# A change to a kernel

A Trainium2 kernel in raw Bass. Each change is traced through the code before it is run; then its result is given, and at the end why.

## The inputs

From the reference program:

~~~python
kernel_name = 'mk_seq_preln_d4_jaxref_r8_fb8ea1'
~~~

The reference program's inputs, by name, type and shape:

~~~text
L0_attn_x: float32 [4, 1024, 128]
L0_attn_W_Q: float32 [128, 128]
L0_attn_W_K: float32 [128, 128]
L0_attn_W_V: float32 [128, 128]
L0_attn_W_O: float32 [128, 128]
L0_ffn_w_gate: float32 [128, 8]
L0_ffn_w_expert: float32 [128, 128]
L0_ffn_b_expert: float32 [128]
L1_attn_qkv_w: float32 [3072, 128]
L1_attn_z_w: float32 [1024, 128]
L1_attn_b_w: float32 [8, 128]
L1_attn_a_w: float32 [8, 128]
L1_attn_conv_w: float32 [3072, 1, 4]
L1_attn_dt_bias: float32 [8]
L1_attn_A_log: float32 [8]
L1_attn_norm_w: float32 [128]
L1_attn_out_w: float32 [128, 1024]
L1_ffn_Wqkv: float32 [6, 128, 3072]
L1_ffn_q_scale: float32 [6, 64]
L1_ffn_k_scale: float32 [6, 64]
L1_ffn_Wo: float32 [6, 1024, 128]
L1_ffn_ln_g: float32 [6, 128]
L1_ffn_ln_b: float32 [6, 128]
L1_ffn_W1: float32 [6, 128, 682]
L1_ffn_b1: float32 [6, 682]
L1_ffn_W2: float32 [6, 341, 128]
L1_ffn_b2: float32 [6, 128]
L2_ffn_gate_w: float32 [8, 128]
L2_ffn_w1: float32 [8, 256, 128]
L2_ffn_w2: float32 [8, 128, 256]
L2_ffn_w3: float32 [8, 256, 128]
L3_attn_Wq: float32 [128, 128]
L3_attn_Wk: float32 [128, 128]
L3_attn_Wv: float32 [128, 128]
L3_attn_Wb: float32 [128, 4]
L3_attn_conv_q_w: float32 [128, 4]
L3_attn_conv_k_w: float32 [128, 4]
L3_attn_conv_v_w: float32 [128, 4]
L3_attn_local_w: float32 [128, 7]
L3_attn_mid_w: float32 [128, 25]
L3_attn_r_w1: float32 [184, 368]
L3_attn_r_b1: float32 [368]
L3_attn_r_w2: float32 [368, 16]
L3_attn_r_b2: float32 [16]
L3_attn_mix_w: float32 [4, 32]
L3_attn_onorm_w: float32 [32]
L3_attn_Wo: float32 [128, 128]
L3_ffn_router_w: float32 [8, 128]
L3_ffn_router_b: float32 [8]
L3_ffn_expert_w: float32 [8, 128, 128]
L3_ffn_expert_b: float32 [8, 128]
~~~

## The kernel

This version passes the check below. Parts that the changes do not touch are left out, as marked.

~~~python
from contextlib import ExitStack
import numpy as np
import concourse.bass as bass
from concourse import mybir
F32 = mybir.dt.float32
U32 = mybir.dt.uint32
ACT = mybir.ActivationFunctionType
ALU = mybir.AluOpType
AX = mybir.AxisListType
ds = bass.ds
P = 128
BATCH = 4
BLOCKS = 8
TILES = BATCH * BLOCKS
# ... lines 15 to 26 left out
    def sb(self, name, shape, dt=F32):
        return self.ctx.enter_context(self.nc.sbuf_tensor(f"{self.name}_{name}", shape, dt))
# ... lines 29 to 71 left out
def layernorm_stage(nc, X, XN, XNT, c):
    NGROUPS = TILES // LN_GROUP
    with Stage(nc, f"ln{nc.next_id()}") as st:
# ... lines 75 to 79 left out
        with nc.Block(no_gpsimd_drain=True) as block:
            @block.vector
            def _(v):
                def measure(g):
# ... lines 84 to 91 left out
                    r = slice(g * LN_GROUP, (g + 1) * LN_GROUP)
                    v.tensor_scalar(var[:, r], mv[:, r, 1], LN_EPS, None, ALU.add).then_inc(s["var_ready"], 1)
                def normalize(g):
                    r = slice(g * LN_GROUP, (g + 1) * LN_GROUP)
                    v.wait_ge(s["std_ready"], g + 1)
                    v.reciprocal(rstd[:, r], std[:, r]).then_inc(s["rstd_done"], 1)
                    v.wait_ge(s["rstd_done"], g + 1)
                    for i in range(g * LN_GROUP, (g + 1) * LN_GROUP):
                        last = v.tensor_scalar(XN[:, i, :], X[:, i, :], mv[:, i, 0:1], rstd[:, i:i + 1],
                                               ALU.subtract, ALU.mult)
                        if i % G == G - 1:
                            last.then_inc(s["xn_ready"], 1)
                measure(0)
                for g in range(1, NGROUPS):
                    measure(g)
                    normalize(g - 1)
                normalize(NGROUPS - 1)
                v.wait_ge(s["xn_ready"], TILES // G)
            @block.scalar
            def _(a):
                for g in range(NGROUPS):
                    r = slice(g * LN_GROUP, (g + 1) * LN_GROUP)
                    a.wait_ge(s["var_ready"], g + 1)
                    a.activation(std[:, r], var[:, r], ACT.Sqrt).then_inc(s["std_ready"], 1)
                for n in range(TILES // G):
                    a.wait_ge(s["turned_ready"], n + 1)
                    a.activation(XNT[:, n * G * P:(n + 1) * G * P], turned[:, n % 4, :],
                                 ACT.Copy).then_inc(s["xnt_done"], 1)
                a.wait_ge(s["xnt_done"], TILES // G)
            @block.tensor
            def _(pe):
                for n in range(TILES // G):
                    pe.wait_ge(s["xn_ready"], n + 1)
                    if n >= 4:
                        pe.wait_ge(s["xnt_done"], n - 3)
                    for j in range(G):
                        last = pe.transpose(turned[:, n % 4, j * P:(j + 1) * P], XN[:, n * G + j, :], c.ident)
                    last.then_inc(s["turned_ready"], 1)
        st.end_step()
def load_turned(nc, name, pairs, c):
    with Stage(nc, name) as st:
        raw = st.sb("raw", [P, len(pairs), P])
        turned = st.ps("turned", (P, 4, 512))
        s = st.sems("loaded turned_ready copied")
        with nc.Block(no_gpsimd_drain=True) as block:
            @block.sync
            def _(sp):
                for n, (dst, src) in enumerate(pairs):
                    a, b = src.shape
                    sp.dma_start(raw[0:a, n, 0:b], src).then_inc(s["loaded"], 16)
            @block.tensor
            def _(pe):
                pe.wait_ge(s["loaded"], 16 * len(pairs))
                for n, (dst, src) in enumerate(pairs):
                    a, b = src.shape
                    if n >= 4:
                        pe.wait_ge(s["copied"], n - 3)
                    pe.transpose(turned[0:b, n % 4, 0:a], raw[0:a, n, 0:b], c.ident[0:a, 0:a]).then_inc(s["turned_ready"], 1)
            @block.vector
            def _(v):
                for n, (dst, src) in enumerate(pairs):
                    a, b = src.shape
                    v.wait_ge(s["turned_ready"], n + 1)
                    v.tensor_copy(dst, turned[0:b, n % 4, 0:a]).then_inc(s["copied"], 1)
                v.wait_ge(s["copied"], len(pairs))
        st.end_step()
HEADS0 = 16
# ... lines 159 to 168 stand in the diff
ROUNDS0 = len(SCORE_ROUNDS)
DIAGONAL = [kb // 4 == k for k, kb, _ in WEIGH_ROUNDS]
CHUNK_END = (3, ROUNDS0 - 1)
class HeadPlan:
    def __init__(self):
        self.slot, self.ring = {}, {}
        self.slot_a, self.slot_v, self.ring_a, self.ring_v = [], [], [], []
        for n in range(4):
            self.add_slot(("qkv", 0, n), "av")
        self.add_slot(("q", 0), "a")
        self.add_slot(("k", 0), "a")
        for s in range(SETS + 2):
            for r in range(ROUNDS0):
                for half in range(2):
                    if s < SETS:
                        self.add_slot(("score", s, r, half), "v")
                    if 1 <= s <= SETS:
                        for j in WEIGH_HEADS[half]:
                            self.add_ring(("weigh", s - 1, r, j), "a")
                if s % NGRP == NGRP - 1 and s + 1 < SETS and 1 <= r <= 4:
                    self.add_slot(("qkv", s // NGRP + 1, r - 1), "av")
                if s + 1 < SETS and r == 9:
                    self.add_slot(("q", s + 1), "a")
                    self.add_slot(("k", s + 1), "a")
                if s < SETS and r == 7:
                    self.add_ring(("q2", s, 0), "a")
                if 1 <= s <= SETS and r == 1:
                    self.add_ring(("q2", s - 1, 1), "a")
                if 1 <= s <= SETS and r == 6:
                    self.add_ring(("o", s - 1, 0), "v")
                if s >= 2 and r == 2:
                    self.add_ring(("o", s - 2, 1), "v")
                if s >= 2 and (s - 2) % NGRP == NGRP - 1:
                    if r == 5:
                        self.add_ring(("ot", (s - 2) // NGRP, 0), "a")
                        self.add_ring(("ot", (s - 2) // NGRP, 1), "a")
                    if r == 9:
                        self.add_ring(("out", (s - 2) // NGRP, 0), "v")
                        self.add_ring(("out", (s - 2) // NGRP, 1), "v")
    def add_slot(self, key, readers):
        self.slot[key] = len(self.slot_a)
        self.slot_a.append((self.slot_a[-1] if self.slot_a else 0) + ("a" in readers))
        self.slot_v.append((self.slot_v[-1] if self.slot_v else 0) + ("v" in readers))
    def add_ring(self, key, reader):
        self.ring[key] = len(self.ring_a)
        self.ring_a.append((self.ring_a[-1] if self.ring_a else 0) + (reader == "a"))
        self.ring_v.append((self.ring_v[-1] if self.ring_v else 0) + (reader == "v"))
    def ring_read_a(self, key):
        return self.ring_a[self.ring[key]]
    def ring_read_v(self, key):
        return self.ring_v[self.ring[key]]
    def slot_read_a(self, key):
        return self.slot_a[self.slot[key]]
# ... lines 222 to 235 stand in the diff
            s = st.sems("loaded q_zeroed zeroed")
            with nc.Block(no_gpsimd_drain=True) as block:
                @block.sync
                def _(sp):
                    sp.dma_start(slopes[:], alibi).then_inc(s["loaded"], 16)
                @block.gpsimd
# ... lines 242 to 258 stand in the diff
                    v.wait_ge(s["zeroed"], 2)
            st.end_step()
        with Stage(nc, "a0h") as st:
            causal_heads(nc, st, X, XNT, c, WT, WOT, Qtok, Ktok, Vaug, pv)
def causal_heads(nc, st, X, XNT, c, WT, WOT, Qtok, Ktok, Vaug, pv):
    plan = HeadPlan()
    QT = st.sb("QT", [P, 2, SEQ])
    KT = st.sb("KT", [P, 3, SEQ])
    QT2 = st.sb("QT2", [P, 2, 512])
    E = st.sb("E", [P, 3, HG, 512])
    part = st.sb("part", [P, 2, 2, HG])
    O = st.sb("O", [P, 2, BLOCKS, P])
    sums = st.sb("sums", [P, 2, 512])
    rsum = st.sb("rsum", [P, 4, HG])
    OT = st.sb("OT", [P, 2, 512])
# ... lines 274 to 280 stand in the diff
    def ring_of(key):
        return ring[:, plan.ring[key] % 3, :]
    def heads_of(g, j0, n):
        return slice(g * HG + j0, g * HG + j0 + n)
    with nc.Block(no_gpsimd_drain=True) as block:
        @block.tensor
        def _(pe):
            def take_slot(key):
                i = plan.slot[key]
                if i >= 2:
                    if plan.slot_a[i - 2]:
                        pe.wait_ge(s["slot_a"], plan.slot_a[i - 2])
                    if plan.slot_v[i - 2]:
                        pe.wait_ge(s["slot_v"], plan.slot_v[i - 2])
                return slot_of(key)
            def take_ring(key):
                i = plan.ring[key]
                if i >= 3:
                    if plan.ring_a[i - 3]:
                        pe.wait_ge(s["ring_a"], plan.ring_a[i - 3])
                    if plan.ring_v[i - 3]:
                        pe.wait_ge(s["ring_v"], plan.ring_v[i - 3])
                return ring_of(key)
            def project(b, n):
                o = take_slot(("qkv", b, n))
                for k in range(2):
                    at = (b * BLOCKS + 2 * n + k) * P
                    last = pe.matmul(o[:, k, 0:3 * P], XNT[:, at:at + P], WT[:].rearrange("p w n -> p (w n)"),
                                     start=True, stop=True)
                last.then_inc(s["slot_full"], 1)
            def turn(n, tok, key):
                o = take_slot(key)
                for t in range(BLOCKS):
                    last = pe.transpose(o[:, t // 4, t % 4 * P:(t % 4 + 1) * P],
                                        tok[:, t, heads_of(n % NGRP, 0, HG), :].rearrange("p h r -> p (h r)"), c.ident)
# ... lines 316 to 332 stand in the diff
            def again(n, r, half):
# ... lines 334 to 340 stand in the diff
                k, kb, w = WEIGH_ROUNDS[r]
                m = n * ROUNDS0 + r
                pe.wait_ge(s["ring_a"], plan.ring_read_a(("weigh", n, r, WEIGH_HEADS[1][1])))
                if DIAGONAL[r]:
                    pe.wait_ge(s["diagonal"], n * sum(DIAGONAL) + sum(DIAGONAL[:r + 1]))
# ... lines 346 to 352 stand in the diff
            def turn_shifted(n, k):
                o = take_ring(("q2", n, k))
                if k == 0:
                    pe.wait_ge(s["slot_v"], plan.slot_read_v(("score", n, 3, 1)))
                else:
                    pe.wait_ge(s["max_done"], n + 1)
                for t in range(4):
                    last = pe.transpose(o[:, t * P:(t + 1) * P],
                                        Qtok[:, n // NGRP % 2, 4 * k + t, heads_of(n % NGRP, 0, HG), :]
                                        .rearrange("p h r -> p (h r)"), c.ident)
                last.then_inc(s["ring_full"], 1)
            def turn_sums(n, k):
                o = take_ring(("o", n, k))
                pe.wait_ge(s["sums_out"], 2 * n + k + 1)
                for t in range(4):
                    last = pe.transpose(o[:, t * P:(t + 1) * P], sums[:, k, t * P:(t + 1) * P], c.ident)
                last.then_inc(s["ring_full"], 1)
            def turn_mixed(b, k):
                o = take_ring(("ot", b, k))
                pe.wait_ge(s["ring_v"], plan.ring_read_v(("o", b * NGRP + NGRP - 1, k)))
                for t in range(4):
                    last = pe.transpose(o[:, t * P:(t + 1) * P], O[:, b % 2, 4 * k + t, :], c.ident)
                last.then_inc(s["ring_full"], 1)
            def output(b, k):
                o = take_ring(("out", b, k))
                pe.wait_ge(s["ring_a"], plan.ring_read_a(("ot", b, k)))
                for t in range(4):
                    last = pe.matmul(o[:, t * P:(t + 1) * P], OT[:, k, t * P:(t + 1) * P], WOT[:], start=True, stop=True)
                last.then_inc(s["ring_full"], 1)
            for n in range(4):
                project(0, n)
            turn_set(0)
            for n in range(SETS + 2):
                if n < SETS:
                    pe.wait_ge(s["slot_a"], plan.slot_read_a(("k", n)))
                for r in range(ROUNDS0):
                    if 1 <= n <= SETS and r in (0, 4):
                        pe.wait_ge(s["ring_a"], plan.ring_read_a(("q2", n - 1, r // 4)))
                    for half in range(2):
                        if n < SETS:
                            score(n, r, half)
                        if 1 <= n <= SETS:
                            again(n - 1, r, half)
                    if r == 0 and n >= 2:
                        weigh(n - 2, ROUNDS0 - 1)
                    if r >= 1 and 1 <= n <= SETS:
                        weigh(n - 1, r - 1)
                    if n % NGRP == NGRP - 1 and n + 1 < SETS and 1 <= r <= 4:
                        project(n // NGRP + 1, r - 1)
                    if n + 1 < SETS and r == 9:
                        turn_set(n + 1)
                    if n < SETS and r == 7:
                        turn_shifted(n, 0)
                    if 1 <= n <= SETS and r == 1:
                        turn_shifted(n - 1, 1)
                    if 1 <= n <= SETS and r == 6:
                        turn_sums(n - 1, 0)
                    if n >= 2 and r == 2:
                        turn_sums(n - 2, 1)
                    if n >= 2 and (n - 2) % NGRP == NGRP - 1:
                        if r == 5:
                            turn_mixed((n - 2) // NGRP, 0)
                            turn_mixed((n - 2) // NGRP, 1)
                        if r == 9:
                            output((n - 2) // NGRP, 0)
                            output((n - 2) // NGRP, 1)
        @block.scalar
        def _(a):
# ... lines 421 to 427 stand in the diff
                last.then_inc(s["slot_a"], 1)
            def keep(key, to):
                a.wait_ge(s["slot_full"], plan.slot[key] + 1)
                a.activation(to, slot_of(key).rearrange("p k n -> p (k n)"), ACT.Copy).then_inc(s["slot_a"], 1)
            def keep_set(n):
                keep(("q", n), QT[:, n % 2, :])
                keep(("k", n), KT[:, n % 3, :])
            def exps(n, r):
                k, kb, w = WEIGH_ROUNDS[r]
                m = n * ROUNDS0 + r
                if m >= 3:
                    a.wait_ge(s["weighed"], m - 2)
                for half in range(2):
                    for j in WEIGH_HEADS[half]:
                        key = ("weigh", n, r, j)
                        a.wait_ge(s["ring_full"], plan.ring[key] + 1)
                        a.activation(E[:, m % 3, j, 0:w], ring_of(key)[:, 0:w], ACT.Exp).then_inc(s["ring_a"], 1)
            def take_sums(n, k):
                a.wait_ge(s["weighed"], n * ROUNDS0 + CHUNK_END[k] + 1)
                a.activation(sums[:, k, :], pv[:], ACT.Copy).then_inc(s["sums_out"], 1)
            def keep_ring(key, to):
                a.wait_ge(s["ring_full"], plan.ring[key] + 1)
                a.activation(to, ring_of(key), ACT.Copy).then_inc(s["ring_a"], 1)
            for n in range(4):
                split(0, n)
            keep_set(0)
            for n in range(SETS + 2):
                for r in range(ROUNDS0):
                    if 1 <= n <= SETS:
                        exps(n - 1, r)
                    if n >= 2 and r == 0:
                        take_sums(n - 2, 1)
                    if 1 <= n <= SETS and r == CHUNK_END[0] + 1:
                        take_sums(n - 1, 0)
                    if n % NGRP == NGRP - 1 and n + 1 < SETS and 1 <= r <= 4:
                        split(n // NGRP + 1, r - 1)
                    if n + 1 < SETS and r == 9:
                        keep_set(n + 1)
                    if n < SETS and r == 7:
                        keep_ring(("q2", n, 0), QT2[:, 0, :])
                    if 1 <= n <= SETS and r == 1:
                        keep_ring(("q2", n - 1, 1), QT2[:, 1, :])
                    if n >= 2 and (n - 2) % NGRP == NGRP - 1 and r == 5:
                        keep_ring(("ot", (n - 2) // NGRP, 0), OT[:, 0, :])
                        keep_ring(("ot", (n - 2) // NGRP, 1), OT[:, 1, :])
        @block.gpsimd
        def _(g):
            for n in range(SETS):
                for r in range(ROUNDS0):
# ... lines 477 to 482 stand in the diff
        @block.vector
        def _(v):
            mask = c.neg_upper.unsqueeze(1).broadcast_to([P, 2, P])
            count = {"masked": 0, "rsum": 0}
# ... lines 487 to 493 stand in the diff
            def row_max(n, r):
                t, k, w = SCORE_ROUNDS[r]
                if k == t // 4:
                    for half in range(2):
                        key = ("score", n, r, half)
                        v.wait_ge(s["slot_full"], plan.slot[key] + 1)
                        diag = slot_of(key)[:, :, w - P:w]
                        v.tensor_tensor(diag, diag, mask, ALU.add).then_inc(s["masked"], 1)
                        count["masked"] += 1
                for half in range(2):
                    key = ("score", n, r, half)
                    hs = heads_of(n % NGRP, 2 * half, 2)
                    to = Qtok[:, n // NGRP % 2, t, hs, MAX_ROW] if t < 4 else part[:, t % 2, k, 2 * half:2 * half + 2]
                    if k == t // 4:
                        v.wait_ge(s["masked"], count["masked"] - 1 + half)
                    else:
                        v.wait_ge(s["slot_full"], plan.slot[key] + 1)
                    last = v.tensor_reduce(to, slot_of(key)[:, :, 0:w], AX.X, ALU.max, negate=True)
                    last.then_inc(s["slot_v"], 1)
                if k == 1:
                    v.wait_ge(s["slot_v"], plan.slot_read_v(key))
                    last = v.tensor_tensor(Qtok[:, n // NGRP % 2, t, heads_of(n % NGRP, 0, HG), MAX_ROW],
                                           part[:, t % 2, 0, :], part[:, t % 2, 1, :], ALU.min)
                    if t == BLOCKS - 1:
                        last.then_inc(s["max_done"], 1)
            def normalize(n, k):
                key = ("o", n, k)
                v.wait_ge(s["ring_full"], plan.ring[key] + 1)
                o = ring_of(key).rearrange("p (t h d) -> p t h d", t=4, h=HG)
                count["rsum"] += 1
                v.reciprocal(rsum[:], o[:, :, :, HD0]).then_inc(s["rsum_done"], 1)
                v.wait_ge(s["rsum_done"], count["rsum"])
                g = n % NGRP
                v.tensor_tensor(O[:, n // NGRP % 2, 4 * k:4 * k + 4, g * HG * HD0:(g + 1) * HG * HD0]
                                .rearrange("p t (h d) -> p t h d", d=HD0), o[:, :, :, 0:HD0],
                                rsum[:].unsqueeze(3).broadcast_to([P, 4, HG, HD0]), ALU.mult).then_inc(s["ring_v"], 1)
            def add_output(b, k):
                key = ("out", b, k)
                v.wait_ge(s["ring_full"], plan.ring[key] + 1)
                mine = X[:, b * BLOCKS + 4 * k:b * BLOCKS + 4 * k + 4, :]
                v.tensor_tensor(mine, ring_of(key).rearrange("p (t d) -> p t d", t=4), mine,
                                ALU.add).then_inc(s["ring_v"], 1)
            for n in range(4):
                split(0, n)
            for n in range(SETS + 2):
                for r in range(ROUNDS0):
                    if n < SETS:
                        row_max(n, r)
                    if n % NGRP == NGRP - 1 and n + 1 < SETS and 1 <= r <= 4:
                        split(n // NGRP + 1, r - 1)
                    if 1 <= n <= SETS and r == 6:
                        normalize(n - 1, 0)
                    if n >= 2 and r == 2:
                        normalize(n - 2, 1)
                    if n >= 2 and (n - 2) % NGRP == NGRP - 1 and r == 9:
                        add_output((n - 2) // NGRP, 0)
                        add_output((n - 2) // NGRP, 1)
            v.wait_ge(s["ring_v"], plan.ring_read_v(("out", BATCH - 1, 1)))
    st.end_step()
EXPERTS = 8
CAPACITY = 100
def l0_ffn_stage(nc, X, XNT, c, w_gate, w_expert, b_expert):
# ... lines 556 to 651 left out
def l1_gates_stage(nc, XNT, c, a_b_wT, dt_row, alog_row, g_all, beta_all):
    H = HEADS1
# ... lines 654 to 714 left out
def l1_attention_stage(nc, X, XNT, c, d):
    H = HEADS1
    xnt4 = XNT[:].rearrange("p (b s) -> p b s", b=BATCH)
    with Stage(nc, "a1") as outer:
# ... lines 719 to 722 left out
        rows = outer.sb("rows", [1, 2 * H + P])
        norm_w = outer.sb("norm_w", [P, 1, P])
        masks = outer.sb("masks", [P, len(LEVELS), P])
        with Stage(nc, "a1c") as st:
            pn = st.ps("pn", (P, P))
            s = st.sems("loaded row_ready done")
            with nc.Block(no_gpsimd_drain=True) as block:
                @block.sync
                def _(sp):
                    sp.dma_start(rows[:, 0:H], d["L1_attn_dt_bias"].rearrange("(a d) -> a d", a=1)).then_inc(s["loaded"], 16)
                    sp.dma_start(rows[:, H:2 * H], d["L1_attn_A_log"].rearrange("(a d) -> a d", a=1)).then_inc(s["loaded"], 16)
                    sp.dma_start(rows[:, 2 * H:], d["L1_attn_norm_w"].rearrange("(a d) -> a d", a=1)).then_inc(s["loaded"], 16)
# ... lines 735 to 737 left out
                def _(pe):
                    pe.wait_ge(s["loaded"], 64)
                    pe.matmul(pn[:], c.ones[0:1, :], rows[:, 2 * H:], start=True, stop=True).then_inc(s["row_ready"], 1)
# ... lines 741 to 746 left out
        l1_gates_stage(nc, XNT, c, abT, rows[:, 0:H], rows[:, H:2 * H], g_all, beta_all)
# ... lines 748 to 786 left out
def delta_chunk_steps(nc, st, X, xnt4, c, wT, taps, S, hist, gh, bh, masks, norm_w):
# ... lines 788 to 804 left out
    def pipeline_step(block, k, chained, prepare=None, recur=None):
        @block.tensor
        def _(pe):
# ... lines 808 to 832 left out
            if prepare is not None:
# ... lines 834 to 836 left out
                for n, m in enumerate((c.upto, c.after, c.ones)):
# ... lines 838 to 903 left out
        def _(a):
# ... lines 905 to 912 left out
            if prepare is not None:
# ... lines 914 to 916 left out
                for at, n in enumerate((1, 0, 2)):
# ... lines 918 to 1105 left out
def l1_ffn_stage(nc, X, padded, XNT, c, d):
    Y = padded[:, 1:TILES + 1, :]
    with Stage(nc, "w") as outer:
# ... lines 1109 to 1132 left out
        with nc.Fori(0, DEPTH) as l:
            with Stage(nc, "wl") as st:
# ... lines 1135 to 1137 left out
                with nc.Block(no_gpsimd_drain=True) as block:
                    @block.sync
                    def _(sp):
# ... lines 1141 to 1148 left out
                        for n, (k0, k1) in enumerate(PIECES):
# ... lines 1150 to 1187 left out
def window_attention_steps(nc, st, Y, XNT, c, scaled, band, has_prev, shifts, wqkv, wo):
    H = HEADSW
# ... lines 1190 to 1221 left out
    def pipeline_step(block, k, u, project=None, score=None, attend=None):
        w = 1 - u
        @block.gpsimd
        def _(g):
# ... lines 1226 to 1238 left out
            if project is not None:
                for n, done in enumerate(("q_rot", "k_sum")):
# ... lines 1241 to 1324 left out
        def _(pe):
# ... lines 1326 to 1340 left out
            def turn(n, first, done):
                for i in range(H // 2):
                    last = pe.transpose(front[:, first + i // 4, (i % 4) * P:(i % 4 + 1) * P],
                                        rot[:, n, 2 * i:2 * i + 2, :].rearrange("p h d -> p (h d)"), c.ident)
                last.then_inc(s[done], 1)
# ... lines 1346 to 1408 left out
            if project is not None:
# ... lines 1410 to 1412 left out
                turn(0, 2, "qT_ps")
# ... lines 1414 to 1419 left out
            if project is not None:
                pe.wait_ge(s["k_rot"], k + 1)
                pe.wait_ge(s["v_ready"], k + 1)
                turn(1, 0, "kT_ps")
# ... lines 1424 to 1535 left out
def geglu_steps(nc, st, Y, c, shifts, w1, w2, b1, b2, gb):
# ... lines 1537 to 1548 left out
    with nc.Fori(0, BATCH) as b:
# ... lines 1550 to 1555 left out
        with nc.Fori(0, BLOCKS // G) as i:
            with nc.Block(no_gpsimd_drain=True) as block:
                mine = Y[:, ds(b * BLOCKS + i * G, G), :]
                @block.scalar
                def _(a):
# ... lines 1561 to 1563 left out
                    for n, (k0, k1) in enumerate(PIECES):
# ... lines 1565 to 1568 left out
                def _(pe):
# ... lines 1570 to 1579 left out
                    for n, (k0, k1) in enumerate(PIECES):
# ... lines 1581 to 1587 left out
                    for j in range(G):
                        for n, (k0, k1) in enumerate(PIECES):
# ... lines 1590 to 1594 left out
                def _(v):
# ... lines 1596 to 1615 left out
                    for n, (k0, k1) in enumerate(PIECES):
# ... lines 1617 to 1626 left out
def l2_attention_stage(nc, X, XN, XNT, c):
    with Stage(nc, "a2") as st:
# ... lines 1629 to 1642 left out
        with nc.Fori(0, BATCH) as b:
            with nc.Block(no_gpsimd_drain=True) as block:
# ... lines 1645 to 1655 left out
                def _(g):
                    g.memset(xv[:, :, P:P + 1], 1.0)
                    g.tensor_copy(xv[:, :, 0:P], XN[:, ds(b * BLOCKS, BLOCKS), :]).then_inc(s["xv_ready"], 1)
# ... lines 1659 to 1716 left out
def l2_ffn_stage(nc, X, XNT, c, gate_w, w1, w2, w3):
    with Stage(nc, "f2") as outer:
# ... lines 1719 to 1722 left out
        for n, pairs in enumerate((
# ... lines 1724 to 1875 left out
def l3_paths_stage(nc, outer, XNT, c, d, outs):
# ... lines 1877 to 1888 left out
    with Stage(nc, "a3w") as st:
        s = st.sems("loaded")
        with nc.Block(no_gpsimd_drain=True) as block:
            @block.sync
            def _(sp):
                loads = [(proj[:, n, :], d[f"L3_attn_W{w}"]) for n, w in enumerate("qkv")]
                loads += [(taps[:, n, :], d[f"L3_attn_conv_{w}_w"]) for n, w in enumerate("qkv")]
# ... lines 1896 to 1907 left out
    with nc.Fori(0, BATCH) as b:
        with Stage(nc, "a3p") as st:
            rawp = st.ps("rawp", (P, 3, SEQ))
            s = st.sems("raw_ready raw_copied conv_ready th_ready silu_ready done chain")
            with nc.Block(no_gpsimd_drain=True) as block:
# ... lines 1913 to 1930 left out
                def _(v):
# ... lines 1932 to 1944 left out
                    for n, dst in enumerate((qk[:, 0, :], qk[:, 1, :], vh[:, MID - 1:])):
# ... lines 1946 to 1955 left out
def l3_chunk_steps(nc, st, XNT, c, b, wb, masks, qk, vh, lm, S, outs):
# ... lines 1957 to 1959 left out
    xs, q, k0, kn, kn_tok, q2, k2, R, u = (st.sb(n, [P, P]) for n in
                                           ("xs", "q", "k0", "kn", "kn_tok", "q2", "k2", "R", "u"))
# ... lines 1962 to 1966 left out
    small, tok, ups, sps = (st.ps(n, four) for n in ("small", "tok", "ups", "sps"))
# ... lines 1968 to 1972 left out
    def head(h):
        return slice(h * HD3, (h + 1) * HD3)
    with nc.Fori(0, BLOCKS) as ch:
        with nc.Block(no_gpsimd_drain=True) as block:
# ... lines 1977 to 1987 left out
            def _(a):
                a.wait_ge(s["q_ready"], 1)
                a.activation(k2[:], k0[:], ACT.Square)
                a.activation(q2[:], q[:], ACT.Square).then_inc(s["sq_ready"], 1)
# ... lines 1992 to 1996 left out
                a.activation(kn[:], tok[:, 3, :], ACT.Copy).then_inc(s["kn_ready"], 1)
# ... lines 1998 to 2003 left out
            def _(pe):
# ... lines 2005 to 2009 left out
                pe.transpose(tok[:, 0, :], k0[:], c.ident)
# ... lines 2011 to 2014 left out
                pe.matmul(small[:, 0, 0:HEADS3], q2[:], c.head_blocks[:, 0:P:HD3], start=True, stop=True)
# ... lines 2016 to 2018 left out
                pe.transpose(tok[:, 3, :], kn_tok[:], c.ident).then_inc(s["kn_ps"], 1)
# ... lines 2020 to 2049 left out
            def _(v):
# ... lines 2051 to 2063 left out
                v.tensor_tensor(kn_tok[:].rearrange("p (h d) -> p h d", h=HEADS3),
                                tok[:, 0, :].rearrange("p (h d) -> p h d", h=HEADS3),
# ... lines 2066 to 2099 left out
def l3_router_stage(nc, outer, X, XNT, c, d, outs):
# ... lines 2101 to 2108 left out
    rows = outer.sb("rows", [1, 2, P])
    mixw = outer.sb("mixw", [P, 2, P])
    with Stage(nc, "a3v") as st:
        pr = st.ps("pr", (P, 2, P))
        s = st.sems("loaded rows_ready rows_ps")
        with nc.Block(no_gpsimd_drain=True) as block:
            @block.sync
            def _(sp):
                loads = [(rw1a[:], d["L3_attn_r_w1"][0:P, :]), (rw1b[:], d["L3_attn_r_w1"][P:P + FEATS, :]),
                         (rb1[:], d["L3_attn_r_b1"].rearrange("(a d) -> a d", a=1)),
                         (rb2[:], d["L3_attn_r_b2"].rearrange("(a d) -> a d", a=1)), (wo[:], d["L3_attn_Wo"]),
                         (rows[:, 0, :], d["L3_attn_mix_w"].rearrange("(a h) e -> a (h e)", a=1))]
                loads += [(rw2[0:k1 - k0, n, :], d["L3_attn_r_w2"][k0:k1, :]) for n, (k0, k1) in enumerate(HC)]
                loads += [(rows[:, 1, h * HD3:(h + 1) * HD3], d["L3_attn_onorm_w"].rearrange("(a d) -> a d", a=1))
# ... lines 2123 to 2128 left out
            def _(pe):
                pe.wait_ge(s["loaded"], 16 * 13)
                pe.matmul(flat(pr[:]), c.ones[0:1, :], rows[:].rearrange("a n d -> a (n d)"), start=True,
                          stop=True).then_inc(s["rows_ps"], 1)
            @block.vector
            def _(v):
                v.wait_ge(s["rows_ps"], 1)
                v.tensor_copy(mixw[:], pr[:])
                for n, (k0, k1) in enumerate(HC):
                    v.tensor_scalar(rw2[0:k1 - k0, n, :], rw2[0:k1 - k0, n, :], 0.5, None, ALU.mult)
        st.end_step()
    with Stage(nc, "a3s") as st:
# ... lines 2141 to 2163 left out
        with nc.Fori(0, TILES // G) as i:
            with nc.Block(no_gpsimd_drain=True) as block:
# ... lines 2166 to 2192 left out
                def _(pe):
# ... lines 2194 to 2207 left out
                    for j in range(G):
# ... lines 2209 to 2213 left out
                        for n, (k0, k1) in enumerate(HC):
# ... lines 2215 to 2217 left out
                        for n, (k0, k1) in enumerate(HC):
# ... lines 2219 to 2230 left out
                def _(v):
# ... lines 2232 to 2240 left out
                    for n, (x, y) in enumerate(PAIRS):
# ... lines 2242 to 2336 left out
                        for j in range(G):
                            if j >= 2:
                                pe.wait_ge(s["y_used"], j - 1)
                            for k in range(0, EXPERTS, 4):
                                o = y[:, j % 2, k:k + 4, :].rearrange("p e d -> p (e d)")
                                pe.matmul(o, xs[:, j * P:(j + 1) * P], ewT[:, k:k + 4, :].rearrange("p e d -> p (e d)"),
                                          start=True, stop=False)
                                last = pe.matmul(o, c.ones[0:1, :], eb[:, k * P:(k + 4) * P], start=False, stop=True)
                            last.then_inc(s["y_ready"], 1)
                    @block.vector
                    def _(v):
                        step = Chain(v, s["chain"])
                        v.wait_ge(s["logits_ready"], 1)
                        step(v.tensor_copy(lg[:], logits[:]))
                        for j in range(G):
                            last = v.max(top[:, j, :], lg[:, j, :])
                        step(last)
                        v.tensor_tensor(ex[:], lg[:], top[:, :, 0:1].broadcast_to([P, G, EXPERTS]),
                                        ALU.subtract).then_inc(s["shifted"], 1)
                        for j in range(G):
                            last = v.max_index(at[:, j, :], top[:, j, :], lg[:, j, :])
                        step(last)
                        step(v.tensor_copy(atf[:], at[:]))
                        v.wait_ge(s["exps"], 1)
                        step(v.tensor_reduce(total[:], ex[:], AX.X, ALU.add))
                        step(v.reciprocal(weight[:], total[:]))
                        for j in range(G):
                            last = v.tensor_scalar(choice[:, j, :], c.count8, atf[:, j, 0:1], weight[:, j:j + 1],
                                                   ALU.is_equal, ALU.mult)
                        step(last)
                        for j in range(G):
                            v.wait_ge(s["y_ready"], j + 1)
                            v.tensor_tensor(picked[:, j % 2], y[:, j % 2], spread(choice[:, j, :], P),
                                            ALU.mult).then_inc(s["y_used"], 1)
                            v.wait_ge(s["y_used"], j + 1)
                            step(v.tensor_reduce(summed[:, j, :], picked[:, j % 2].rearrange("p e d -> p d e"),
                                                 AX.X, ALU.add))
                        v.tensor_tensor(X[:, ds(i * G, G), :], summed[:], X[:, ds(i * G, G), :],
                                        ALU.add).then_inc(s["added"], 1)
                        v.wait_ge(s["added"], 1)
                st.end_step()
def build(nc, d, out, stages):
    with ExitStack() as ctx:
        def sb(name, shape):
            return ctx.enter_context(nc.sbuf_tensor(name, shape, F32))
        X = sb("X", [P, TILES, P])
        consts = sb("consts", [P, len(SQUARES) * P + 8])
        c = Constants(consts)
        load_stage(nc, X, d["L0_attn_x"], d["const_squares"], c)
        for k, stage in enumerate(SUBLAYERS):
            if k in stages:
                with ExitStack() as inner:
                    padded = inner.enter_context(nc.sbuf_tensor(f"XN{k}", [P, TILES + 2, P], F32))
                    XN = padded[:, 1:TILES + 1, :]
                    XNT = inner.enter_context(nc.sbuf_tensor(f"XNT{k}", [P, TILES * P], F32))
                    layernorm_stage(nc, X, XN, XNT, c)
                    stage(nc, d, X, padded if stage is sub3 else XN, XNT, c)
        with Stage(nc, "store") as st:
            s = st.sems("stored")
            with nc.Block(no_gpsimd_drain=True) as block:
                @block.sync
                def _(sp):
                    sp.dma_start(out.rearrange("b (t p) d -> p (b t) d", p=P), X[:]).then_inc(s["stored"], 16)
# ... lines 2400 to 2406 stand in the diff
def sub2(nc, d, X, XN, XNT, c):
    l1_attention_stage(nc, X, XNT, c, d)
def sub3(nc, d, X, padded, XNT, c):
    l1_ffn_stage(nc, X, padded, XNT, c, d)
def sub4(nc, d, X, XN, XNT, c):
    l2_attention_stage(nc, X, XN, XNT, c)
def sub5(nc, d, X, XN, XNT, c):
    l2_ffn_stage(nc, X, XNT, c, d["L2_ffn_gate_w"], d["L2_ffn_w1"], d["L2_ffn_w2"], d["L2_ffn_w3"])
def sub6(nc, d, X, XN, XNT, c):
    l3_attention_stage(nc, X, XNT, c, d)
def sub7(nc, d, X, XN, XNT, c):
    l3_ffn_stage(nc, X, XNT, c, d["L3_ffn_router_w"], d["L3_ffn_router_b"], d["L3_ffn_expert_w"],
                 d["L3_ffn_expert_b"])
def more_constants():
    j, i = np.arange(P)[:, None], np.arange(P)[None, :]
    masks = [(j // (2 * n) == i // (2 * n)) & (j // n % 2 == 0) & (i // n % 2 == 1) for n in LEVELS]
    half = np.arange(0, HDW, 2, dtype=np.float32)
    t = np.arange(SEQ, dtype=np.float32)
    freqs = t[:, None] * (np.float32(1.0) / np.float32(10000.0) ** (half / np.float32(HDW)))[None, :]
    power = (t - SEQ // 2) / np.float32(WINDOW // 2)
    scale = ((half + 0.4 * HDW) / (1.4 * HDW)).astype(np.float64)[None, :] ** power[:, None]
    cos, sin = np.cos(freqs.astype(np.float64)), np.sin(freqs.astype(np.float64))
    rope = [np.concatenate([cos * w, cos * w], 1) if n == 0 else np.concatenate([-sin * w, sin * w], 1)
            for w in (scale, 1.0 / scale) for n in range(2)]
    rope = np.stack(rope).reshape(4, BLOCKS, P, HDW).transpose(2, 0, 1, 3)
    rope = np.concatenate([rope, rope[:, :, 0:1]], axis=2)
    has_prev = np.zeros((P, 2, BLOCKS + 1))
    has_prev[P - 1, 0, 1:BLOCKS] = 1.0
    has_prev[:, 1, 1:BLOCKS] = 1.0
    query = (np.arange(BLOCKS)[None, :] * P + np.arange(P)[:, None])[:, :, None]
    key = (np.arange(BLOCKS)[:, None] * P - WINDOW + np.arange(KEYS)[None, :])[None]
    seen = (key <= query) & (key >= query - WINDOW) & (key >= 0)
    return {"const_level_masks": np.stack(masks, axis=1), "const_rope": rope, "const_has_prev": has_prev,
            "const_band": np.where(seen, 0.0, NEG),
            "const_shifts": np.stack([j == i - 1, (j == P - 1) & (i == 0)], axis=1)}
SUBLAYERS = [sub0, sub1, sub2, sub3, sub4, sub5, sub6, sub7]
SQUARES = ["ident", "ones", "upto", "after", "strict", "neg_upper", "head_blocks"]
def constants():
    i = np.arange(P)
    row, col = i[:, None], i[None, :]
    squares = {
        "ident": row == col,
        "ones": np.ones((P, P)),
        "upto": row <= col,
        "after": row > col,
        "strict": row < col,
        "neg_upper": np.where(col > row, NEG, 0.0),
        "head_blocks": row // 32 == col // 32,
    }
    table = np.concatenate([squares[n].astype(np.float32) for n in SQUARES]
                           + [np.broadcast_to(np.arange(8, dtype=np.float32), (P, 8))], axis=1)
    slopes = 1.0 / np.float32(256.0) ** ((np.arange(HEADS0, dtype=np.float32) + 1) / HEADS0)
    pos = np.arange(SEQ, dtype=np.float32).reshape(BLOCKS, P).T - SEQ // 2
    alibi = pos[:, :, None] * slopes[None, None, :]
    made = {"const_squares": table, "const_alibi": alibi}
    made.update(more_constants())
    return {k: np.ascontiguousarray(a, dtype=np.float32) for k, a in made.items()}
_STAGES = range(8)
def kernel(**inputs):
    import concourse.bacc as _bacc
    from concourse.bass_utils import run_bass_kernel_spmd as _run
    nc = _bacc.Bacc("TRN2", target_bir_lowering=False, num_devices=1)
    arrays, d = {}, {}
# ... lines 2470 to 2477 left out
~~~

## The check

Each version is built for the chip and then run in the instruction-level simulator with its race detector on. The run must end, and the outputs must be finite and agree with the reference within bounds. A version can fail by a data race, a semaphore race, a deadlock, NaN or inf, wrong values, a read of memory that it has not written, or a refusal by the build. The simulator fills memory that was never written with NaN and refuses most reads of bytes that still belong to an earlier tile.

## Change 1, to the kernel above

~~~diff
--- before.py
+++ after.py
@@ -159,10 +159,9 @@
 HD0 = P // HEADS0
 HG = 4
 ROWS = P // HG
-VW = 16
 NGRP = HEADS0 // HG
 SETS = BATCH * NGRP
-SLOPE_ROW, MAX_ROW, HEADROOM_ROW = HD0, HD0 + 1, HD0 + 2
+SLOPE_ROW, MAX_ROW = HD0, HD0 + 1
 HEADROOM = 16.0
 SCORE_ROUNDS = [(t, k, min(512, (t + 1) * P - k * 512)) for t in range(BLOCKS) for k in range(t // 4 + 1)]
 WEIGH_ROUNDS = [(k, kb, min(512, (k + 1) * 512 - kb * P)) for k in range(2) for kb in range(4 * (k + 1))]
@@ -222,14 +221,14 @@
     def slot_read_v(self, key):
         return self.slot_v[self.slot[key]]
 WEIGH_HEADS = ((2, 3), (0, 1))
-def l0_attention_stage(nc, X, XNT, c, W_Q, W_K, W_V, W_O, alibi):
+def l0_attention_stage(nc, X, XN, XNT, c, W_Q, W_K, W_V, W_O, alibi):
     with Stage(nc, "a0") as outer:
         WT = outer.sb("WT", [P, 3, P])
         WOT = outer.sb("WOT", [P, P])
         load_turned(nc, "a0w", [(WT[:, 0, :], W_Q), (WT[:, 1, :], W_K), (WT[:, 2, :], W_V), (WOT[:], W_O)], c)
         Qtok = outer.sb("Qtok", [P, 2, BLOCKS, HEADS0, ROWS])
-        Ktok = outer.sb("Ktok", [P, BLOCKS, HEADS0, ROWS])
-        Vaug = outer.sb("Vaug", [P, 2, BLOCKS, HEADS0, VW])
+        Ktok = XN.rearrange("p t (h r) -> p (t h) r", r=ROWS).rearrange("p (t h) r -> p t h r", h=HEADS0)
+        Vaug = outer.sb("Vaug", [P, 2, BLOCKS, HEADS0, ROWS])
         slopes = outer.sb("slopes", [P, BLOCKS, HEADS0])
         pv = outer.ps("pv")
         with Stage(nc, "a0c") as st:
@@ -242,17 +241,17 @@
                 def _(g):
                     g.memset(Qtok[:], 0.0).then_inc(s["q_zeroed"], 1)
                     g.wait_ge(s["q_zeroed"], 1)
-                    g.memset(Qtok[:, :, :, :, SLOPE_ROW:HEADROOM_ROW + 1], 1.0).then_inc(s["q_zeroed"], 1)
-                    g.wait_ge(s["q_zeroed"], 2)
+                    g.memset(Qtok[:, :, :, :, SLOPE_ROW:SLOPE_ROW + 1], 1.0).then_inc(s["q_zeroed"], 1)
+                    g.memset(Qtok[:, :, :, :, MAX_ROW:MAX_ROW + 1], HEADROOM).then_inc(s["q_zeroed"], 1)
+                    g.wait_ge(s["q_zeroed"], 3)
                 @block.vector
                 def _(v):
-                    v.memset(Ktok[:], 0.0)
+                    v.memset(Ktok, 0.0)
                     v.memset(Vaug[:], 0.0)
                     v.memset(pv[:], 0.0)
                     v.tensor_scalar(WT[:, 0, :], WT[:, 0, :], HD0 ** -0.5, None, ALU.mult).then_inc(s["zeroed"], 1)
                     v.wait_ge(s["zeroed"], 1)
                     v.memset(Ktok[:, :, :, MAX_ROW:MAX_ROW + 1], 1.0)
-                    v.memset(Ktok[:, :, :, HEADROOM_ROW:HEADROOM_ROW + 1], -HEADROOM)
                     v.memset(Vaug[:, :, :, :, HD0:HD0 + 1], 1.0)
                     v.wait_ge(s["loaded"], 16)
                     v.tensor_copy(Ktok[:, :, :, SLOPE_ROW], slopes[:]).then_inc(s["zeroed"], 1)
@@ -274,7 +273,7 @@
     slots = st.ps("slots", (P, 4, 512))
     ring = st.ps("ring", (P, 3, 512))
     s = st.sems("slot_full slot_a slot_v ring_full ring_a ring_v weighed sums_out max_done masked "
-                "diagonal rsum_done")
+                "diagonal rsum_done max_reset")
     def slot_of(key):
         n = plan.slot[key] % 2
         return slots[:, 2 * n:2 * n + 2, :]
@@ -316,17 +315,19 @@
                 last.then_inc(s["slot_full"], 1)
             def turn_set(n):
                 b = n // NGRP
+                if n % NGRP == 0 and b >= 2:
+                    pe.wait_ge(s["max_reset"], b - 1)
                 if n % NGRP == 0:
                     pe.wait_ge(s["slot_a"], plan.slot_read_a(("qkv", b, 3)))
                     pe.wait_ge(s["slot_v"], plan.slot_read_v(("qkv", b, 3)))
                 turn(n, Qtok[:, b % 2], ("q", n))
-                turn(n, Ktok[:], ("k", n))
+                turn(n, Ktok, ("k", n))
             def score(n, r, half):
                 t, k, w = SCORE_ROUNDS[r]
                 o = take_slot(("score", n, r, half))
                 for i in range(2):
                     j = 2 * half + i
-                    rows = slice(j * ROWS, j * ROWS + MAX_ROW)
+                    rows = slice(j * ROWS, (j + 1) * ROWS)
                     last = pe.matmul(o[:, i, 0:w], QT[rows, n % 2, t * P:(t + 1) * P],
                                      KT[rows, n % 3, k * 512:k * 512 + w], start=True, stop=True)
                 last.then_inc(s["slot_full"], 1)
@@ -334,7 +335,7 @@
                 k, kb, w = WEIGH_ROUNDS[r]
                 for j in WEIGH_HEADS[half]:
                     o = take_ring(("weigh", n, r, j))
-                    rows = slice(j * ROWS, j * ROWS + HEADROOM_ROW + 1)
+                    rows = slice(j * ROWS, (j + 1) * ROWS)
                     pe.matmul(o[:, 0:w], KT[rows, n % 3, kb * P:(kb + 1) * P], QT2[rows, k, 512 - w:512],
                               start=True, stop=True).then_inc(s["ring_full"], 1)
             def weigh(n, r):
@@ -346,7 +347,7 @@
                 if kb == 0 and 2 * n + k > 0:
                     pe.wait_ge(s["sums_out"], 2 * n + k)
                 for j in range(HG):
-                    last = pe.matmul(pv[j * ROWS:j * ROWS + VW, 512 - w:512],
+                    last = pe.matmul(pv[j * ROWS:(j + 1) * ROWS, 512 - w:512],
                                      Vaug[:, n // NGRP % 2, kb, n % NGRP * HG + j, :], E[:, m % 3, j, 0:w],
                                      start=(kb == 0), stop=(r in CHUNK_END))
                 last.then_inc(s["weighed"], 1)
@@ -421,7 +422,7 @@
             def split(b, n):
                 key = ("qkv", b, n)
                 a.wait_ge(s["slot_full"], plan.slot[key] + 1)
-                for w, tok in enumerate((Qtok[:, b % 2], Ktok[:], Vaug[:, b % 2])):
+                for w, tok in enumerate((Qtok[:, b % 2], Ktok, Vaug[:, b % 2])):
                     last = a.activation(tok[:, 2 * n, :, 0:HD0],
                                         slot_of(key)[:, 0, w * P:(w + 1) * P].rearrange("p (h d) -> p h d", d=HD0),
                                         ACT.Copy)
@@ -477,6 +478,10 @@
                     if DIAGONAL[r]:
                         m = n * ROUNDS0 + r
                         g.wait_ge(s["ring_a"], plan.ring_read_a(("weigh", n, r, WEIGH_HEADS[1][1])))
+                        if r == 4 and n % NGRP == 0 and n > 0:
+                            b = n // NGRP - 1
+                            g.wait_ge(s["ring_a"], plan.ring_read_a(("q2", n - 1, 1)))
+                            g.memset(Qtok[:, b % 2, :, :, MAX_ROW:MAX_ROW + 1], HEADROOM).then_inc(s["max_reset"], 1)
                         g.affine_select(E[:, m % 3, :, 0:P], E[:, m % 3, :, 0:P], pattern=[[0, HG], [1, P]],
                                         compare_op=ALU.is_ge, fill=0.0, base=0,
                                         channel_multiplier=-1).then_inc(s["diagonal"], 1)
@@ -487,7 +492,7 @@
             def split(b, n):
                 key = ("qkv", b, n)
                 v.wait_ge(s["slot_full"], plan.slot[key] + 1)
-                for w, tok in enumerate((Qtok[:, b % 2], Ktok[:], Vaug[:, b % 2])):
+                for w, tok in enumerate((Qtok[:, b % 2], Ktok, Vaug[:, b % 2])):
                     last = v.tensor_copy(tok[:, 2 * n + 1, :, 0:HD0],
                                          slot_of(key)[:, 1, w * P:(w + 1) * P].rearrange("p (h d) -> p h d", d=HD0))
                 last.then_inc(s["slot_v"], 1)
@@ -2400,7 +2405,7 @@
                     sp.wait_ge(s["stored"], 16)
             st.end_step()
 def sub0(nc, d, X, XN, XNT, c):
-    l0_attention_stage(nc, X, XNT, c, d["L0_attn_W_Q"], d["L0_attn_W_K"], d["L0_attn_W_V"], d["L0_attn_W_O"],
+    l0_attention_stage(nc, X, XN, XNT, c, d["L0_attn_W_Q"], d["L0_attn_W_K"], d["L0_attn_W_V"], d["L0_attn_W_O"],
                        d["const_alibi"])
 def sub1(nc, d, X, XN, XNT, c):
     l0_ffn_stage(nc, X, XNT, c, d["L0_ffn_w_gate"], d["L0_ffn_w_expert"], d["L0_ffn_b_expert"])
~~~

### Trace

1. The hunks in order.
 - Constants: `VW` and `HEADROOM_ROW` go; `SLOPE_ROW, MAX_ROW` are 8 and 9.
 - `l0_attention_stage`: takes `XN`; `Ktok` becomes a view of `XN`; `Vaug` widens its last dim from 16 to 32.
 - Setup block: `Qtok` row 8 gets 1.0 and row 9 gets `HEADROOM`; `q_zeroed` counts to 3; the `Ktok` headroom memset goes.
 - `causal_heads`: new semaphore `max_reset`.
 - `turn_set`: a PE wait on `max_reset` when `n % NGRP == 0 and b >= 2`.
 - `score` and `again`: `rows` covers all 32 rows of a head.
 - `weigh`: output is 32 partitions of `pv` per head.
 - Both `split` functions: `Ktok` without `[:]`.
 - GpSimd loop: a reset memset of `Qtok` row 9 that increments `max_reset`.
 - `sub0`: passes `XN`.

2. Constants. `HD0 = 128 // 16 = 8`, `HG = 4`, `ROWS = 32`, `NGRP = 4`, `SETS = 16`. `SCORE_ROUNDS` has 4·1 + 4·2 = 12 entries, so `ROUNDS0 = 12`. `WEIGH_ROUNDS` gives k=0 with kb 0..3 (r 0..3) and k=1 with kb 0..7 (r 4..11), also 12. The removed names `VW` and `HEADROOM_ROW` have no use left in the printed attention code after the diff.

3. `Ktok` as a view. `XN` is `padded[:, 1:TILES + 1, :]`, that is [128, 32, 128]. Splitting 128 as (h=4, r=32) gives `(t h)` = 128 with uniform step 32, and splitting that by 16 gives [128, 8, 16, 32]. The element count 4096 agrees. Does anything still need `XN` as layernorm output? The PE transposes in `layernorm_stage` read it, and the scalar queue waits for `xnt_done` at the end of that block; the attention reads `XNT`. `build` recomputes a fresh `XN` for each sublayer. Every row of the view is written before use: `v.memset(Ktok, 0.0)`, then rows 9 and 8 after `v.wait_ge(s["zeroed"], 1)`. Closed by that wait.

4. Space. Old `Ktok` was 8·16·32·4 = 16384 bytes per partition and is gone. `Vaug` goes from 2·8·16·16·4 = 16384 to 32768. The net is zero, so the SBUF total does not move.

5. Setup block on GpSimd. `g.memset(Qtok[:], 0.0)` makes `q_zeroed` 1, and the wait for 1 follows. The next two memsets hit rows 8 and 9, disjoint bytes, and raise the count to 3; `g.wait_ge(s["q_zeroed"], 3)` needs both. Closed.

6. Arithmetic of the moved headroom. Scores now contract 32 rows: q·k, the slope term, and 16.0·1.0 from row 9; rows 10 to 31 are zero in both. The row maximum becomes max + 16, and the negated reduction stores -(max) - 16 in row 9. The second product over the shifted Q gives s - max - 16. Formerly it gave s - max plus 1·(-16). The same value results, as long as row 9 of `Qtok` holds 16.0 when `turn(n, Qtok...)` transposes it.

7. `weigh`. Output `pv[j * ROWS:(j + 1) * ROWS, ...]` starts at partitions 0, 32, 64, 96 with M=32, and the stationary operand is `Vaug[..., j, :]` with 32 columns, contiguous. The shapes agree. Columns 9..31 of `Vaug` are zero from `v.memset(Vaug[:], 0.0)`, so the added rows of `pv` are finite zeros. The Trainium skill's PSUM page says `first_mm` clears bits by bank and by written quadrant; each head has its own quadrant, so the heads do not clear each other. Closed.

8. Where row 9 needs restoring. For batch 0 (sets 0 to 3, buffer 0) and batch 1 (sets 4 to 7, buffer 1), row 9 is 16.0 from setup. `row_max(n, r)` writes only `heads_of(n % NGRP, ...)`, while `turn_set(n + 1)` reads the next group's heads, so it still finds 16.0 there. For batch 2, buffer 0 holds old maxima, so the reset and the `max_reset` wait are meant to cover that.

9. The consumer. `turn_set(n + 1)` is issued at `n + 1 < SETS and r == 9`. With n = 7 it is `turn_set(8)`: b = 2 and 8 % 4 = 0, so PE issues `pe.wait_ge(s["max_reset"], 1)`. With n = 11 it is `turn_set(12)`: b = 3, wait for 2. For `turn_set(0)` and `turn_set(4)`, b is 0 and 1, so neither waits.

10. The producer. The intended schedule would be n = 4 (b = 0, count 1), n = 8 (count 2), n = 12 (count 3). By count and time that would suit: n = 4 comes well before the wait for set 8. The question is whether the memset is reached at all. The new lines stand at this nesting:
 `if DIAGONAL[r]:` / `m = ...` / `g.wait_ge(s["ring_a"], ...)` / `if r == 4 and n % NGRP == 0 and n > 0:`.
 So the reset needs `DIAGONAL[4]` to be true.

11. `DIAGONAL = [kb // 4 == k for k, kb, _ in WEIGH_ROUNDS]` by hand:
 - r 0..3: k=0, kb 0..3, `kb // 4 = 0`, True.
 - r 4..7: k=1, kb 0..3, `kb // 4 = 0`, not 1, False.
 - r 8..11: k=1, kb 4..7, `kb // 4 = 1`, True.
 `DIAGONAL[4]` is False. The inner `if r == 4` sits under a condition that excludes r = 4 for every n, so no trip emits the memset.

12. Could another line increment `max_reset`? The name occurs three times in the diff: the `st.sems` string, the PE wait, and the unreachable GpSimd memset. The printed PE, scalar, GpSimd and vector blocks hold no other increment. The semaphore stays at 0 while PE waits for 1.

13. Consequence. PE stops at `turn_set(8)` in set 7, round 9. Scalar then waits in `keep(("q", 8), ...)` on `slot_full`, vector soon waits for scores of set 8, and GpSimd waits on `ring_a`. All are downstream of PE and none raises `max_reset`. The state never clears, on any schedule.

14. Does something fail earlier, in sets 0 to 7? The full-row reads in `score` take `QT[rows, n % 2, ...]` and `KT[rows, n % 3, ...]`, all 128 partitions of which `keep_set` writes. The slot and ring waits are unchanged, and `HeadPlan` is untouched. The `Ktok` rewrites by `split(b + 1)` touch only rows 0 to 7, with the same ordering through the q/k slots. The new GpSimd instruction, which could have raced with PE or vector on row 9, never exists. No earlier fault shows.

15. Weighing. The view, the widths, the setup counts and the headroom arithmetic all close. One fault is certain: the wait for `max_reset >= 1` has no increment, because `r == 4` and `DIAGONAL[r]` exclude each other. The forecast is a hang in the first attention stage, at the start of batch 2's first set, found either by the build or by the simulator stopping.

Verdict before the run: it deadlocks (chance of passing: 2 in 100).

### Result

The version deadlocked.

~~~text
DeadlockException: Deadlock detected!
simulate(): machine quiescent with 31 timeline(s) still parked — deadlock:
  core 0 I-10226: parked on SemWait { wait: SyncWait { sync_type: semaphore, id: 97, ant_name: Some("barrier_Pool_Activation_PE_DVE_SP_release"), wait_mode: sem_ge_imm, wait_value: Some(1), wait_reg: None }, receive_overhead_ns: 0 }
  core 0 I-3042: parked on SemWait { wait: SyncWait { sync_type: semaphore, id: 127, ant_name: Some("a0h_max_reset"), wait_mode: sem_ge_imm, wait_value: Some(1), wait_reg: None }, receive_overhead_ns: 12 }
  core 0 I-7213: parked on SemWait { wait: SyncWait { sync_type: semaphore, id: 115, ant_name: Some("a0h_slot_full"), wait_mode: sem_ge_imm, wait_value: Some(217), wait_reg: None }, receive_overhead_ns: 8 }
  core 0 I-8445: parked on SemWait { wait: SyncWait { sync_type: semaphore, id: 119, ant_name: Some("a0h_ring_a"), wait_mode: sem_ge_imm, wait_value: Some(349), wait_reg: None }, receive_overhead_ns: 35 }
[cut]
~~~

## Trying a fix

Steps 10 to 12 found it: I-3042 is parked on `a0h_max_reset` for 1, the wait of `turn_set(8)`, while `r == 4` excludes `DIAGONAL[r]`. The reset needs a diagonal round; `r == 8` is one, in the same set and before `turn_set(8)`.

~~~diff
--- before.py
+++ after.py
@@ -479,5 +479,5 @@
                         m = n * ROUNDS0 + r
                         g.wait_ge(s["ring_a"], plan.ring_read_a(("weigh", n, r, WEIGH_HEADS[1][1])))
-                        if r == 4 and n % NGRP == 0 and n > 0:
+                        if r == 8 and n % NGRP == 0 and n > 0:
                             b = n // NGRP - 1
                             g.wait_ge(s["ring_a"], plan.ring_read_a(("q2", n - 1, 1)))
~~~

The memset is now emitted for n = 4, 8 and 12, in PE's sets 5, 9 and 13, before the waits in sets 7 and 11. Its `ring_a` wait follows the last shifted transposes of the old batch, so no reader of row 9 remains. `row_max` of the new batch comes after `turn_set`. The third increment follows the counted two on one queue. The newly live memset and the later batches' values are the remaining risk, and a small one. Chance of passing: 90 in 100.

The patched version passed the check.

The patched version passed, so the hang is gone and the third increment did no harm; it was not run on a chip. This cures the fault: the memset really restores 16.0 in row 9 before `turn_set(8)` and `turn_set(12)`. No part of the change is given up. The memset at n = 12 prepares `Qtok` for no later batch. Moving the original `r == 4` block out of `if DIAGONAL[r]:` would be another place to mend.

## Why change 1 failed

A wait needs an increment that the build emits; the code alone shows there was none. Before the change no reset was needed: `score` contracted only rows 0 to 8 of each head, so old maxima in row 9 of `Qtok` did not enter the scores. With all 32 rows read, a reused buffer must get 16.0 back. By the code, a chip would hang too, since nothing raises that semaphore (not run).

The trace in hindsight. Step 11 decided it: with r 4..7 False, `r == 4` can never meet `DIAGONAL[r]`; step 12 then finds no other increment.

One false detail, step 13: "vector soon waits for scores of set 8". PE stops in set 7 before rounds 10 and 11, so vector's next missing input is `("score", 7, 10, 0)`, index 218, a wait for 219. The hang is the same.

The result settles step 15's "either by the build or by the simulator stopping": the simulator stopped. It also shows that the run got as far as `turn_set(8)`, as step 14 expected. The `Ktok` view of step 3 and the moved headroom of step 6 are supported by the patched version, which keeps them.

To carry over. When a change adds a wait whose only increment sits under nested build-time conditions, evaluate those conditions together for every loop value and count the instructions emitted against the value waited for.
